# A change to a kernel

A Trainium2 kernel in Tile. Each change is traced through the code before it is run; then its result is given, and at the end why.

## The inputs

From the reference program:

~~~python
kernel_name = 'mk_seq_preln_d2_jaxref_r8_d3afc8'
~~~

The reference program's inputs, by name, type and shape:

~~~text
L0_attn_x: float32 [8, 512, 128]
L0_attn_wq: float32 [128, 16, 64]
L0_attn_bq: float32 [16, 64]
L0_attn_wk: float32 [128, 16, 64]
L0_attn_bk: float32 [16, 64]
L0_attn_wv: float32 [128, 16, 64]
L0_attn_bv: float32 [16, 64]
L0_attn_wo: float32 [16, 64, 128]
L0_attn_bo: float32 [128]
L0_ffn_w_gate: float32 [352, 128]
L0_ffn_w_up: float32 [352, 128]
L0_ffn_w_down: float32 [128, 352]
L1_attn_Wq: float32 [128, 16, 8]
L1_attn_Wk: float32 [128, 16, 8]
L1_attn_Wv: float32 [128, 16, 8]
L1_attn_Wout: float32 [16, 8, 128]
L1_ffn_norm_w: float32 [128]
L1_ffn_w1: float32 [512, 128]
L1_ffn_w3: float32 [512, 128]
L1_ffn_w2: float32 [128, 512]
L1_ffn_gate_w: float32 [8, 128]
L1_ffn_a1: float32 [8, 16, 128]
L1_ffn_b1: float32 [8, 512, 16]
L1_ffn_a3: float32 [8, 16, 128]
L1_ffn_b3: float32 [8, 512, 16]
L1_ffn_a2: float32 [8, 16, 512]
L1_ffn_b2: float32 [8, 128, 16]
~~~

## The kernel

This version passes the check below. Parts that the changes do not touch are left out, as marked.

~~~python
from contextlib import ExitStack
import concourse.bass as bass
import concourse.tile as tile
from concourse import mybir
from concourse._compat import with_exitstack
from concourse.bass import ts
from concourse.masks import make_identity
F32 = mybir.dt.float32
F32R = mybir.dt.float32r
BF16 = mybir.dt.bfloat16
U32 = mybir.dt.uint32
AF = mybir.ActivationFunctionType
ALU = mybir.AluOpType
AX = mybir.AxisListType
P = 128
NB = 8
S = 512
NT = S // P
D = 128
HD0 = 1024
NC0 = HD0 // P
FF = 352
FP = 384
NF0 = FP // P
H1 = 16
NG = 4
E = 8
R = 16
FM = 512
NFM = FM // P
VW = 10
NEG = -1.0e30
class View:
    def __init__(self, buf, shape, path=()):
        self.buf, self.shape, self.path = buf, tuple(shape), path
    def _new(self, shape, *step):
        return View(self.buf, shape, (*self.path, step))
    def __getitem__(self, key):
        keys = key if isinstance(key, tuple) else (key,)
        shape, at = [], 0
        for k in keys:
            n = self.shape[at]
            if isinstance(k, slice):
                shape.append(len(range(*k.indices(n))))
            elif not isinstance(k, int):
                shape.append(k.size)
            at += 1
        return self._new((*shape, *self.shape[at:]), "__getitem__", (key,), {})
    def rearrange(self, pattern, **sizes):
        left, right = pattern.split("->")
        asked, at = dict(sizes), 0
        for group in _groups(left):
            n, free = self.shape[at], []
            for name in group:
                if name in sizes:
                    n //= sizes[name]
                else:
                    free.append(name)
            for name in free:
                sizes[name] = n
            at += 1
        shape = []
        for group in _groups(right):
            n = 1
            for name in group:
                n *= sizes[name]
            shape.append(n)
        return self._new(shape, "rearrange", (pattern,), asked)
    def unsqueeze(self, d):
        return self._new((*self.shape[:d], 1, *self.shape[d:]), "unsqueeze", (d,), {})
    def to_broadcast(self, shape):
        return self._new(shape, "to_broadcast", (list(shape),), {})
    def bitcast(self, dtype):
        return self._new(self.shape, "bitcast", (dtype,), {})
    def real(self):
        v = self.buf.place
        for name, a, k in self.path:
            v = getattr(v, name)(*a, **k)
        return v
def _groups(side):
    out, inside = [], None
    for word in side.replace("(", " ( ").replace(")", " ) ").split():
        if word == "(":
            inside = []
        elif word == ")":
            out.append(inside)
            inside = None
        elif inside is None:
            out.append([word])
        else:
            inside.append(word)
    return out
class Buf:
    def __init__(self, tag=None, place=None):
        self.tag, self.place = tag, place
        self.writer, self.readers = None, []
        self.first, self.users = None, {}
class Step:
    def __init__(self, number, engine, lane):
        self.number, self.engine, self.rank, self.lane = number, engine, 0.0, lane
        self.calls, self.needs, self.takes, self.uses = [], {}, [], {}
        self.cost, self.slow = 0.0, 0.0
        self.start = self.end = None
class Plan:
    HOP = {"tensor": 0.25, "vector": 0.12, "scalar": 0.12, "gpsimd": 0.15, "sync": 0.2}
    def __init__(self, nc):
        self.nc, self.steps, self.open = nc, [], None
        self.lane, self.tags = None, {}
        self.engines = {n: Engine(self, n) for n in (*self.HOP, "either")}
    def tag(self, name, places):
        self.tags[name] = list(places)
    def tile(self, tag, shape):
        buf = Buf(tag)
        place = self.tags[tag][0]
        v = View(buf, place.shape)
        whole = list(place.shape[1:])
        n, have = 1, 1
        for s in shape[1:]:
            n *= s
        for s in whole:
            have *= s
        if list(shape[1:]) != whole:
            if len(whole) > 1:
                names = " ".join(f"a{i}" for i in range(len(whole)))
                v = v.rearrange(f"p {names} -> p ({names})")
            if n != have:
                v = v[:, 0:n]
            if len(shape) > 2:
                names = [f"b{i}" for i in range(len(shape) - 1)]
                v = v.rearrange(
                    f"p ({' '.join(names)}) -> p {' '.join(names)}", **dict(zip(names, shape[1:]))
                )
        return v[0 : shape[0]] if shape[0] != P else v
    def fixed(self, place):
        return View(Buf(place=place), place.shape)
    def one_go(self):
        return OneGo(self)
    def together(self):
        return Together(self)
    def span(self, lane, low, high):
        return Span(self, lane, low, high)
    def add(self, engine, method, a, k):
        step = self.open
        if step is None:
            step = Step(len(self.steps), engine, self.lane)
            self.steps.append(step)
        elif step.engine is None:
            step.engine = engine
        assert step.engine == engine
        out = [k["out"]] if "out" in k else [a[0]]
        ins = [x for x in (*a[0 if "out" in k else 1 :], *k.values()) if isinstance(x, View)]
        if k.get("accum_out") is not None:
            out.append(k["accum_out"])
        step.calls.append((method, a, k))
        fast = "vector" if engine == "either" else engine
        if method is not None:
            step.cost += cost(fast, method, out[0], ins, a, k)
        if engine == "either":
            step.slow += cost("gpsimd", method, out[0], ins, a, k)
        for v in ins:
            if all(v is not o for o in out) and isinstance(v, View):
                self.reads(step, v.buf)
        for v in out:
            if isinstance(v, View):
                self.writes(step, v.buf)
    def reads(self, step, buf):
        assert buf.writer is not None or buf.tag is None
        if buf.writer is not None and buf.writer is not step:
            step.needs[buf.writer] = True
        buf.readers.append(step)
        self.used(step, buf)
    def writes(self, step, buf):
        for s in (buf.writer, *buf.readers):
            if s is not None and s is not step:
                step.needs[s] = True
        buf.writer, buf.readers = step, []
        if buf.first is None and buf.tag is not None:
            buf.first = step
            step.takes.append(buf)
        self.used(step, buf)
    def used(self, step, buf):
        buf.users[step] = True
        step.uses[buf] = True
    def ordered(self):
# ... lines 185 to 197 left out
        for s in self.steps:
            if not left[s]:
                waiting[s.engine].append(s)
        turns = {}
        for s in sorted(self.steps, key=lambda s: (s.rank, s.number), reverse=True):
# ... lines 203 to 207 left out
        while done < len(self.steps):
            for e in self.HOP:
                while busy[e] <= now:
                    best, kept = None, set()
                    shared = waiting["either"] if e in ("vector", "gpsimd") else []
                    ready = [s for s in (*waiting[e], *shared) if ready_at[s] <= now]
                    for s in sorted(ready, key=lambda s: (s.rank, s.number)):
# ... lines 215 to 243 left out
                    for n in then[s]:
# ... lines 245 to 247 left out
                        if not left[n]:
                            waiting[n.engine].append(n)
            times = [t for t, _, _ in ends if t > now]
            times += [busy[e] for e in self.HOP if busy[e] > now]
# ... lines 252 to 267 left out
    def issue(self):
        for s in self.ordered():
            for b in s.takes:
                b.place = self.tags[b.tag][self.slots[b]]
            e = getattr(self.nc, s.engine)
            for method, a, k in s.calls:
                if method is None:
                    continue
                a = [x.real() if isinstance(x, View) else x for x in a]
                k = {n: x.real() if isinstance(x, View) else x for n, x in k.items()}
                getattr(e, method)(*a, **k)
class OneGo:
    def __init__(self, plan):
        self.plan = plan
    def __enter__(self):
        p = self.plan
        assert p.open is None
        p.open = Step(len(p.steps), None, p.lane)
        p.steps.append(p.open)
    def __exit__(self, *_):
        self.plan.open = None
class Together:
    def __init__(self, plan):
        self.plan = plan
    def __enter__(self):
        self.first = len(self.plan.steps)
    def __exit__(self, *_):
        some = self.plan.steps[self.first :]
        for s in some[1:]:
            for n in s.needs:
                if n not in some:
                    some[0].needs[n] = True
class Span:
    def __init__(self, plan, lane, low, high):
        self.plan, self.lane, self.low, self.high = plan, lane, low, high
    def __enter__(self):
        self.plan.lane = self.lane
        self.first = len(self.plan.steps)
    def __exit__(self, *_):
        steps = self.plan.steps[self.first :]
        total, done = sum(s.cost for s in steps) or 1.0, 0.0
        for s in steps:
            s.rank = self.low + (self.high - self.low) * done / total
            done += s.cost
class Nc:
    def __init__(self, plan):
        for name, engine in plan.engines.items():
            setattr(self, name, engine)
class Engine:
    def __init__(self, plan, name):
        self.plan, self.name = plan, name
    def __getattr__(self, method):
        return lambda *a, **k: self.plan.add(self.name, method, a, k)
def _free(v):
    n = 1
    for s in v.shape[1:]:
        n *= s
    return n
def cost(engine, method, out, ins, a, k):
    n = _free(out)
    wide = max([n] + [_free(v) for v in ins])
    if engine == "tensor":
        if method == "transpose":
            return 0.17
        lhs, rhs = (list(a) + [k.get("lhsT"), k.get("rhs")])[1:3]
        rows, cols, n = lhs.shape[0], _free(lhs), _free(rhs)
        if BF16 in (getattr(lhs, "dtype", None), getattr(rhs, "dtype", None)):
            return 0.08
        if rows < 64:
            return 0.12 + n * 0.25e-3
        if cols < 64:
            return 0.04 + n * 0.48e-3
        return 0.03 + n * 2.1e-3
    if engine == "vector":
        if method == "reciprocal":
            return 0.06 + n * 6.42e-3
        if method == "tensor_scalar":
            return 0.15 + n * 0.6e-3
        if method == "bn_stats":
            return 0.28
        return 0.15 + wide * 1.07e-3
    if engine == "scalar":
        at_each = [k.get(w) for w in ("bias", "scale")]
        return 0.16 + wide * 0.83e-3 + sum(
            t for v, t in zip(at_each, (0.1, 0.13)) if v is not None and not isinstance(v, float)
        )
    if engine == "gpsimd":
        if method == "affine_select":
            return 0.45
        if method == "memset":
            return 0.15
        if k.get("op") == ALU.pow or ALU.pow in a:
            return 1.15
        return 0.12 + n * 2.4e-3
    return 0.66
LANES = ("linear", "fp4", "attention", "experts")
SBUF = (
    ("x", [P, NT, D], 5, F32),
    *((f"st {lane}", [P, NT, 6], 1, F32) for lane in LANES),
    *((f"mv {lane}", [P, NT, 2], 2, F32) for lane in LANES),
    *((f"s4 {lane}", [P, NT], 12, F32) for lane in LANES),
    ("s1", [P, 1], 8, F32),
    ("xn", [P, NT, D], 1, F32),
    ("xnT", [P, S], 1, F32),
    ("ex", [P, S], 3, F32),
    ("kf", [P, S], 2, F32),
    ("qf", [P, S], 5, F32),
    ("v", [P, S], 2, F32),
    ("z", [P, S], 2, F32),
    ("wk_o", [P, D], 5, F32),
    ("xf", [P, NT, D], 2, F32),
    ("xfT", [P, S], 1, F32),
    ("half", [P, 512], 2, F32),
    ("sc", [P, 44], 4, F32),
    ("qa", [P, 704], 2, F32),
    ("h", [P, 2, FF], 2, F32),
    ("hq", [P, 2, FP], 2, F32),
    ("hqT", [P, NF0, P], 2, F32),
    ("xa", [P, NT, D], 1, F32),
    ("xr", [P, NT, D], 1, F32),
    ("xaT", [P, S], 1, F32),
    ("qk", [P, 2, S], 2, F32R),
    ("on", [P, NT, D], 1, F32),
    ("oT", [P, NT, P], 1, F32),
    ("mx", [P, NT, 4], 3, F32),
    ("m2", [P, NT, 4, 2], 2, F32R),
    ("mr", [8, S], 1, F32R),
    ("rz", [P, NT * 4], 2, F32),
    ("pr", [P, 2, S], 4, F32),
    ("tT", [P, S], 1, F32),
    ("pb", [P, NT, E], 1, F32),
    ("mk", [P, 2, S], 1, BF16),
    ("top", [P, 2, NT], 1, F32),
# ... lines 401 to 408 left out
def block_kernel(
    ctx: ExitStack,
    tc: tile.TileContext,
    x: bass.AP,
    wq: bass.AP,
# ... lines 414 to 438 left out
):
    dev = tc.nc
    plan = Plan(dev)
    PSUM = bass.MemoryType.PSUM
    const = ctx.enter_context(tc.tile_pool(name="const", bufs=1))
    sums = ctx.enter_context(tc.tile_pool(name="sums", bufs=1, space=PSUM))
    def places(name, shape, count, dtype=F32, pool=None):
        plan.tag(name, [
            (pool or const).tile(list(shape), dtype, name=f"{name}_{i}", tag=f"{name}_{i}")
            for i in range(count)
        ])
    places("pair", [P, 2, 512], 2, pool=sums)
    places("mid", [P, 512], 1, pool=sums)
    places("ahead", [P, 512], 3, pool=sums)
    for name, shape, count, dtype in SBUF:
        places(name, shape, count, dtype)
    def load(name, src, queue=dev.sync):
        t = const.tile(list(src.shape), F32, name=name, tag=name)
        queue.dma_start(t, src)
        return t
    def load_x(b):
        t = plan.tile("x", [P, NT, D])
        if b == 0:
            plan.add("sync", None, (t,), {})
        else:
            plan.engines["sync"].dma_start(t, x[b].rearrange("(t p) d -> p t d", p=P))
        return t
    dev.sync.dma_start(plan.tags["x"][0], x[0].rearrange("(t p) d -> p t d", p=P))
    bqkv_sb = load("bqkv_sb", bqkv)
    wk_sb = load("wk_sb", wk)
    wv_sb = load("wv_sb", wv)
    wq_sb = load("wq_sb", wq)
    wo_sb = load("wo_sb", wo.rearrange("(c p) o -> p c o", p=P), dev.scalar)
    bo_sb = load("bo_sb", bo.rearrange("(o i) -> o i", i=1), dev.scalar)
    wst = plan.tags["um"][0].rearrange("p a b s -> p (a b s)")[:, 0 : 3 * NF0 * D].rearrange(
        "p (i c d) -> p i c d", i=3, c=NF0
    )
    dev.gpsimd.memset(wst[:, 0:2, 2, :], 0.0)
    dev.gpsimd.memset(wst[:, 2, 2, :], 0.0)
    for i, w in enumerate((w_gate, w_up)):
        dev.sync.dma_start(wst[:, i, 0:2, :], w[0:256].rearrange("(c p) d -> p c d", p=P))
        dev.sync.dma_start(wst[0:96, i, 2, :], w[256:FF])
    dev.sync.dma_start(wst[:, 2].rearrange("p c d -> p (c d)")[:, 0:FF], w_down)
    wide = plan.tags["act"][0].rearrange("p i (h c) -> p i h c", c=32)
    for i, w in enumerate((aq, ak)):
        dev.sync.dma_start(wide[:, i], w.rearrange("d (h c) -> d h c", c=32))
    aqk_sb = const.tile([P, 2, H1, 8], F32, name="aqk_sb", tag="aqk_sb")
    dev.gpsimd.tensor_copy(aqk_sb, wide[:, :, :, 0:8])
    aq_sb, ak_sb = (aqk_sb[:, i].rearrange("p h c -> p (h c)") for i in range(2))
    av_sb = load("av_sb", av)
# ... lines 489 to 501 left out
    ident = const.tile([P, P], F32, name="ident", tag="ident")
    make_identity(dev, ident)
    ident16 = const.tile([P, P], BF16, name="ident16", tag="ident16")
    dev.vector.tensor_copy(ident16, ident)
    mask_q = const.tile([P, P], BF16, name="mask_q", tag="mask_q")
    dev.gpsimd.memset(mask_q, 0.0)
    dev.gpsimd.affine_select(
        out=mask_q, in_=mask_q, pattern=[[-1, P]], compare_op=ALU.is_ge,
        fill=NEG, base=0, channel_multiplier=1,
    )
    neghalf = const.tile([P, NT], F32, name="neghalf", tag="neghalf")
    dev.gpsimd.memset(neghalf, -0.5)
    rank = const.tile([P, NT, E], F32, name="rank", tag="rank")
    for e in range(E):
        dev.gpsimd.memset(rank[:, :, e : e + 1], float(E - e))
    bqk1_sb = const.tile([P, 2, NC0], F32, name="bqk1_sb", tag="bqk1_sb")
    dev.vector.tensor_scalar(bqk1_sb, bqkv_sb[:, 0:2, :], 1.0, None, ALU.add)
    eps_sb = const.tile([P, 1], F32, name="eps_sb", tag="eps_sb")
    dev.gpsimd.memset(eps_sb, 1e-6)
    vas = [const.tile([P, NT, H1, VW], F32, name=f"va{i}", tag=f"va{i}") for i in range(2)]
    for t in vas:
        dev.gpsimd.memset(t, 0.0)
        dev.gpsimd.memset(t[:, :, :, 8:9], 1.0)
    NKT = 4
    kTs = [const.tile([P, S], F32R, name=f"kT{i}", tag=f"kT{i}") for i in range(NKT)]
    qTs = [const.tile([P, S], F32R, name=f"qT{i}", tag=f"qT{i}") for i in range(NKT)]
    for t in kTs:
        dev.vector.tensor_scalar(t, wq_sb[:, 0:S], 0.0, 1.0, ALU.mult, ALU.add)
    wT = const.tile([P, 3, NF0, P], F32, name="wT", tag="wT")
    nc = Nc(plan)
    vas = [plan.fixed(t) for t in vas]
    kTs = [plan.fixed(t) for t in kTs]
    qTs = [plan.fixed(t) for t in qTs]
    wT = plan.fixed(wT)
    memory = ctx.enter_context(tc.tile_pool(name="memory", bufs=1, space=bass.MemoryType.DRAM))
    stacks = [
        plan.fixed(memory.tile([2, 4, P, S], F32, name=f"stacks{i}", tag=f"stacks{i}"))
        for i in range(2)
    ]
    wst = plan.fixed(wst)
    one_go, together, new = plan.one_go, plan.together, plan.tile
    xs = {}
    def rsqrt_plus(src, eps):
        t = new(f"s4 {plan.lane}", [P, NT])
        nc.vector.tensor_scalar(t, src, eps, None, ALU.add)
        o = new(f"s4 {plan.lane}", [P, NT])
        nc.gpsimd.tensor_tensor(o, t, neghalf, ALU.pow)
        return o
    def ln_stats(xt):
        st = new(f"st {plan.lane}", [P, NT, 6])
        mv = new(f"mv {plan.lane}", [P, NT, 2])
        for t in range(NT):
            nc.vector.bn_stats(st[:, t, :], xt[:, t, :])
        for t in range(NT):
            nc.vector.bn_aggr(mv[:, t, :], st[:, t, :])
        return mv, rsqrt_plus(mv[:, :, 1], 1e-5)
    def ln_apply(dst, xt, mv, rstd):
        off = new(f"s4 {plan.lane}", [P, NT])
        nc.vector.scalar_tensor_tensor(off, mv[:, :, 0], -1.0, rstd, ALU.mult, ALU.mult)
        for t in range(NT):
            nc.scalar.activation(
                dst[:, t, :], xt[:, t, :], AF.Identity,
                bias=off[:, t : t + 1], scale=rstd[:, t : t + 1],
            )
    def transposed(src, n, tag):
        pt = new(tag, [P, 512])
        with one_go():
            for t in range(n):
                nc.tensor.transpose(pt[:, ts(t, P)], src[:, t, :], ident)
        return pt[:, 0 : n * P]
    def normed_T(xt, tag, xn_tag, xnT_tag):
        xn = new(xn_tag, [P, NT, D])
        ln_apply(xn, xt, *ln_stats(xt))
        xnT = new(xnT_tag, [P, S])
        nc.scalar.copy(xnT, transposed(xn, NT, tag))
        return xnT
    def swish(dst, gate, up):
        half = new("half", [P, up.shape[1]])
        nc.scalar.activation(dst, gate, AF.Tanh, scale=0.5)
        nc.scalar.activation(half, up, AF.Copy, scale=0.5)
        nc.vector.scalar_tensor_tensor(dst, dst, 1.0, gate, ALU.add, ALU.mult)
        nc.either.tensor_tensor(dst, dst, half, ALU.mult)
    def linear_attention(b):
        xnT = normed_T(xs[b], "ahead", "xn", "xnT")
        def feature(c, i, w, tag, **accum):
            pw = new("ahead", [P, S])
            nc.tensor.matmul(pw, w[:, ts(c, P)], xnT, start=True, stop=True)
            ex, f = new("ex", [P, S]), new(tag, [P, S])
            nc.scalar.activation(ex, pw, AF.Exp, bias=bqkv_sb[:, i, c : c + 1])
            nc.scalar.activation(f, pw, AF.Identity, bias=bqk1_sb[:, i, c : c + 1])
            nc.vector.tensor_scalar(ex, ex, -1.0, 1.0, ALU.add, ALU.add)
            nc.vector.scalar_tensor_tensor(f, ex, 1.0, f, ALU.min, ALU.max, **accum)
            return f
        def products(c):
            ks, kv = new("s1", [P, 1]), new("s1", [P, 1])
            kf = feature(c, 1, wk_sb, "kf", accum_out=ks)
            pw = new("ahead", [P, S])
            nc.tensor.matmul(pw, wv_sb[:, ts(c, P)], xnT, start=True, stop=True)
            v = new("v", [P, S])
            nc.scalar.activation(v, pw, AF.Identity, bias=bqkv_sb[:, 2, c : c + 1])
            qf = feature(c, 0, wq_sb, "qf")
            z = new("z", [P, S])
            nc.scalar.activation(z, qf, AF.Identity, bias=eps_sb, scale=ks)
            nc.vector.scalar_tensor_tensor(v, v, 1.0, kf, ALU.mult, ALU.mult, accum_out=kv)
            for part in (slice(0, 256), slice(256, S)):
                nc.vector.reciprocal(z[:, part], z[:, part])
            nc.either.tensor_tensor(qf, qf, z, ALU.mult)
            wk_o = new("wk_o", [P, D])
            nc.scalar.activation(wk_o, wo_sb[:, c, :], AF.Copy, scale=kv)
            return wk_o, qf
        y = new("qf", [P, S])
        for half in range(2):
            pairs = [products(c) for c in range(4 * half, 4 * half + 4)]
            po = new("ahead", [P, S])
            with together():
                for i, (wk_o, qz) in enumerate(pairs):
                    nc.tensor.matmul(po, wk_o, qz, start=(i == 0), stop=(i == 3))
            if half == 0:
                nc.scalar.activation(y, po, AF.Identity, bias=bo_sb)
            else:
                nc.vector.tensor_tensor(y, po, y, ALU.add)
        g = new("z", [P, S])
        nc.scalar.activation(g, y, AF.Square)
        nc.vector.tensor_scalar(g, g, 0.044715, 1.0, ALU.mult, ALU.add)
        nc.either.tensor_tensor(g, g, y, ALU.mult)
        nc.scalar.activation(g, g, AF.Tanh, scale=0.7978845608028654)
        nc.vector.scalar_tensor_tensor(g, g, 1.0, y, ALU.add, ALU.mult)
        pt = transposed(g.rearrange("p (t d) -> p t d", t=NT), NT, "ahead")
        xf = xs[b].rearrange("p t d -> p (t d)")
        nc.vector.scalar_tensor_tensor(xf, pt, 0.5, xf, ALU.mult, ALU.add)
    def quantised(dst, src):
        rows = dst.shape[1]
        n = src.shape[1]
        nb = n // 16
# ... lines 636 to 639 left out
        m = new("qa", [P, n])
        nc.vector.tensor_reduce(sc, src3, AX.X, ALU.max, apply_absolute_value=True)
        nc.vector.tensor_scalar(sc, sc, 1.0 / 6.0, 1e-12, ALU.mult, ALU.max)
        nc.vector.reciprocal(rs, sc)
        nc.vector.tensor_scalar(rs, rs, 1.0 - 2.0 ** -24, None, ALU.mult)
        nc.either.tensor_tensor(
            a.rearrange("p (k i) -> p k i", i=16), src3,
            rs.unsqueeze(2).to_broadcast([P, nb, 16]), ALU.mult,
        )
        nc.vector.tensor_scalar(
# ... lines 650 to 661 left out
    def fp4_weights():
        for i in range(3):
            wqt = new("hq", [P, NF0, D])
            quantised(
                wqt.rearrange("p (w c) (k i) -> p w (c k) i", w=1, i=16),
                wst[:, i].rearrange("p c d -> p (c d)"),
            )
            nc.scalar.copy(
                wT[:, i].rearrange("p c m -> p (c m)"), transposed(wqt, NF0, "ahead")
            )
    def fp4_feed_forward(b):
# ... lines 673 to 680 left out
        for half in range(2):
            h = new("h", [P, 2, FF])
            for j in range(2):
                t = 2 * half + j
                pgu = [new("ahead", [P, FF]) for _ in range(2)]
                with one_go():
                    for i in range(2):
                        nc.tensor.matmul(
                            pgu[i], xqT[:, ts(t, P)],
                            wT[:, i].rearrange("p c m -> p (c m)")[:, 0:FF],
                            start=True, stop=True,
                        )
                swish(h[:, j, :], *pgu)
            hq = new("hq", [P, 2, FP])
            nc.gpsimd.memset(hq[:, :, FF:FP], 0.0)
            quantised(
                hq[:, :, 0:FF].rearrange("p t (k i) -> p t k i", i=16),
# ... lines 698 to 700 left out
            for j in range(2):
                hqT = new("hqT", [P, NF0, P])
                nc.scalar.copy(
                    hqT.rearrange("p c m -> p (c m)"),
                    transposed(
                        hq[:, j, :].rearrange("p (c m) -> p c m", c=NF0), NF0, "ahead"
                    ),
                )
                hqTs.append(hqT)
            pd = new("ahead", [P, 2, D])
            with together():
                for j in range(2):
                    for c in range(NF0):
                        nc.tensor.matmul(
                            pd[:, j, :], hqTs[j][:, c, :], wT[:, 2, c, :],
                            start=(c == 0), stop=(c == NF0 - 1),
                        )
            some = xs[b][:, 2 * half : 2 * half + 2, :]
            nc.vector.tensor_tensor(some, pd, some, ALU.add)
    def projected(b):
        xnT = normed_T(xs[b], "mid", "xa", "xaT")
        pqk = new("pair", [P, 2, S])
        nc.tensor.matmul(pqk[:, 0, :], aq_sb, xnT, start=True, stop=True)
        nc.tensor.matmul(pqk[:, 1, :], ak_sb, xnT, start=True, stop=True)
        upper, lower = new("qk", [P, 2, S]), new("qk", [P, 2, S])
        nc.scalar.copy(upper, pqk)
        nc.vector.tensor_tensor(lower, pqk, upper.bitcast(F32), ALU.subtract)
        pv = new("mid", [P, S])
        with one_go():
            for t in range(NT):
                nc.tensor.matmul(
                    pv[:, ts(t, P)], xnT[:, ts(t, P)], av_sb, start=True, stop=True
                )
        nc.scalar.copy(
            vas[b % 2].rearrange("p t h c -> p (t h) c")[:, :, 0:8],
            pv.rearrange("p (k c) -> p k c", c=8),
        )
        for c in range(4):
            with one_go():
                for which, half in enumerate((c // 2, c % 2)):
                    nc.sync.dma_start(
                        stacks[b % 2][which, c], (upper, lower)[half].bitcast(F32)[:, which, :]
                    )
    def duo(ts_, n, i):
        return ts_[(2 * n + i) % NKT]
    def duo(ts_, n, i):
        return ts_[(2 * n + i) % NKT]
    def spread(n):
        rows = 32 * (n % NG)
        for i in range(2):
            with one_go():
                for h in range(2):
                    mine = slice(rows + 16 * i + 8 * h, rows + 16 * i + 8 * h + 8)
                    for which, dst in enumerate((qTs, kTs)):
                        nc.sync.dma_start(
                            duo(dst, n, i).bitcast(F32)[64 * h : 64 * h + 32, :],
                            stacks[n // NG % 2][which, :, mine, :],
                        )
    def largest(n, t, i, mx):
        w = (t + 1) * P
        psc = new("pair", [P, 2, 512])
        with one_go():
            for h in range(2):
                rows = slice(64 * h, 64 * h + 32)
                nc.tensor.matmul(
                    psc[:, h, 0:w], duo(qTs, n, i)[rows, ts(t, P)], duo(kTs, n, i)[rows, 0:w],
                    start=True, stop=False,
                )
            for h in range(2):
                nc.tensor.matmul(psc[:, h, ts(t, P)], ident16, mask_q, start=False, stop=True)
        nc.vector.tensor_reduce(
            mx[:, t, 2 * i : 2 * i + 2], psc[:, :, 0:w], AX.X, ALU.max, negate=True
        )
    def to_queries(n, mx):
        m2 = new("m2", [P, NT, 4, 2])
        nc.vector.tensor_copy(m2[:, :, :, 0], mx)
        nc.vector.tensor_tensor(m2[:, :, :, 1], mx, m2.bitcast(F32)[:, :, :, 0], ALU.subtract)
        pt = new("mid", [P, S])
        with one_go():
            for t in range(NT):
                nc.tensor.transpose(
                    pt[0:8, ts(t, P)], m2.bitcast(F32)[:, t].rearrange("p j k -> p (j k)"), ident
                )
        mr = new("mr", [8, S])
        nc.scalar.copy(mr, pt[0:8, :])
        with one_go():
            for j in range(4):
                h = j % 2
                nc.sync.dma_start(
                    duo(qTs, n, j // 2).bitcast(F32)[64 * h + 32 : 64 * h + 34, :],
                    mr.bitcast(F32)[2 * j : 2 * j + 2, :],
                )
    def scores(n, t, i):
        w = S - t * P
        psc = new("pair", [P, 2, 512])
        with one_go():
            for h in range(2):
                rows = slice(64 * h, 64 * h + 34)
                nc.tensor.matmul(
                    psc[:, h, 0:w], duo(kTs, n, i)[rows, ts(t, P)],
                    duo(qTs, n, i)[rows, t * P : S], start=True, stop=True,
                )
        pr = new("pr", [P, 2, S])
        nc.scalar.activation(pr[:, :, 0:w], psc[:, :, 0:w], AF.Exp, scale=8.0 ** -0.5)
        nc.gpsimd.affine_select(
            out=pr[:, :, 0:P], in_=pr[:, :, 0:P], pattern=[[0, 2], [1, P]],
            compare_op=ALU.is_ge, fill=0.0, base=0, channel_multiplier=-1,
        )
        return pr
    def group(n, on):
        b, g = n // NG, n % NG
        more = n + 1 < NG * NB
        if more:
            begin(n + 1)
            mx = new("mx", [P, NT, 4])
        po = new("mid", [P, S])
        for t in range(NT):
            prs = []
            for i in range(2):
                if more:
                    largest(n + 1, t, i, mx)
                prs.append(scores(n, t, i))
            with one_go():
                for j in range(4):
                    nc.tensor.matmul(
                        po[32 * j : 32 * j + VW, t * P : S], vas[b % 2][:, t, 4 * g + j, :],
                        prs[j // 2][:, j % 2, 0 : S - t * P],
                        start=(t == 0), stop=(t == NT - 1),
                    )
        if more:
            to_queries(n + 1, mx)
        oT = new("oT", [P, NT, P])
        nc.scalar.copy(oT.rearrange("p t q -> p (t q)"), po)
        pt = transposed(oT, NT, "mid").rearrange("p (k c) -> p k c", c=32)
        rz = new("rz", [P, NT * 4])
        nc.vector.reciprocal(rz, pt[:, :, 8])
        nc.vector.tensor_tensor(
            on.rearrange("p t (h c) -> p t h c", c=8)[:, :, 4 * g : 4 * g + 4, :],
            pt.rearrange("p (t j) c -> p t j c", t=NT)[:, :, :, 0:8],
            rz.rearrange("p (t j) -> p t j", t=NT).unsqueeze(3).to_broadcast([P, NT, 4, 8]),
            ALU.mult,
        )
    def to_model(b, on):
        onT = new("oT", [P, NT, P]).rearrange("p t q -> p (t q)")
        nc.scalar.copy(onT, transposed(on, NT, "mid"))
        pa = new("mid", [P, NT, D])
        with one_go():
            for t in range(NT):
                nc.tensor.matmul(
                    pa[:, t, :], onT[:, ts(t, P)], aout_sb, start=True, stop=True
                )
        nc.vector.tensor_tensor(xs[b], pa, xs[b], ALU.add)
    def begin(n):
        if n % NG == 0:
            projected(n // NG)
        spread(n)
    def causal_attention(b):
        on = new("on", [P, NT, D])
        for n in range(NG * b, NG * b + NG):
            group(n, on)
        to_model(b, on)
    def first_maxima():
        begin(0)
        mx = new("mx", [P, NT, 4])
        for t in range(NT):
            for i in range(2):
                largest(0, t, i, mx)
        to_queries(0, mx)
    given = {}
    def routed(b):
        mv, rstd = ln_stats(xs[b])
        ms = new(f"s4 {plan.lane}", [P, NT])
        nc.vector.tensor_tensor(ms, rstd, rstd, ALU.mult)
        nc.vector.tensor_tensor(ms, ms, mv[:, :, 1], ALU.mult)
        rr = rsqrt_plus(ms, 1e-6)
        nc.vector.tensor_tensor(rr, rr, rstd, ALU.mult)
        nx = new("xr", [P, NT, D])
        ln_apply(nx, xs[b], mv, rr)
        tT = new("tT", [P, S])
        nc.scalar.activation(tT, transposed(nx, NT, "ahead"), AF.Copy, scale=nw_sb)
        pg = new("ahead", [P, NT, E])
        with one_go():
            for t in range(NT):
                nc.tensor.matmul(pg[:, t, :], tT[:, ts(t, P)], gw_sb, start=True, stop=True)
        def per_expert(v):
            return v.unsqueeze(2).to_broadcast([P, NT, E])
        def reduced(src, op):
            o = new(f"s4 {plan.lane}", [P, NT])
            nc.vector.tensor_reduce(o, src, AX.X, op)
            return o
        pb = new("pb", [P, NT, E])
        nc.vector.tensor_tensor(pb, pg, per_expert(reduced(pg, ALU.max)), ALU.subtract)
        nc.scalar.activation(pb, pb, AF.Exp)
        gs = reduced(pb, ALU.add)
        nc.vector.reciprocal(gs, gs)
        nc.vector.tensor_tensor(pb, pb, per_expert(gs), ALU.mult)
        mk = new("mk", [P, 2, S])
        top = new("top", [P, 2, NT])
        for k in range(2):
            nc.vector.tensor_reduce(top[:, k, :], pb, AX.X, ALU.max)
            oh = new("oh", [P, NT, E])
            nc.vector.tensor_tensor(oh, pb, per_expert(top[:, k, :]), ALU.is_equal)
            nc.vector.tensor_tensor(oh, oh, rank, ALU.mult)
            nc.vector.tensor_tensor(oh, oh, per_expert(reduced(oh, ALU.max)), ALU.is_equal)
            if k == 0:
                nc.vector.scalar_tensor_tensor(pb, oh, -2.0, pb, ALU.mult, ALU.add)
# ... lines 907 to 971 left out
        for half in range(2):
# ... lines 973 to 1016 left out
    def heads(w):
        z = np.zeros((D, H1, 32), w.dtype)
        z[:, :, :8] = w
        return z.reshape(D, H1 * 32)
    bias = np.stack([v[f"L0_attn_b{c}"].reshape(NC0, P).T for c in "qkv"], axis=1)
# ... lines 1022 to 1051 left out
def kernel(**inputs):
# ... lines 1053 to 1057 left out
    for i, a in enumerate(_laid_out(inputs)):
        a = np.ascontiguousarray(a)
        arrays[f"in_{i}"] = a
        args.append(
            nc.dram_tensor(f"in_{i}", a.shape, mybir.dt.from_np(a.dtype), kind="ExternalInput").ap()
        )
    args.append(nc.dram_tensor("out_0", (NB, S, D), F32, kind="ExternalOutput").ap())
# ... lines 1065 to 1068 left out
~~~

## The check

Each version is built for the chip and then run in the instruction-level simulator with its race detector on. The run must end, and the outputs must be finite and agree with the reference within bounds. A version can fail by a data race, a semaphore race, a deadlock, NaN or inf, wrong values, a read of memory that it has not written, or a refusal by the build. The simulator fills memory that was never written with NaN and refuses most reads of bytes that still belong to an earlier tile. Tile gives a tile its slot at its first write; tiles of one tag take their slots in the order in which the code first writes them, while other ready work may be reordered; a deadlock over slots is found when the kernel is built.

## Change 1, to the kernel above

~~~diff
--- before.py
+++ after.py
@@ -102,7 +102,7 @@
         self.cost, self.slow = 0.0, 0.0
         self.start = self.end = None
 class Plan:
-    HOP = {"tensor": 0.25, "vector": 0.12, "scalar": 0.12, "gpsimd": 0.15, "sync": 0.2}
+    HOP = {"tensor": 0.1, "vector": 0.1, "scalar": 0.1, "gpsimd": 0.1, "sync": 0.2}
     def __init__(self, nc):
         self.nc, self.steps, self.open = nc, [], None
         self.lane, self.tags = None, {}
@@ -318,6 +318,7 @@
         self.plan, self.name = plan, name
     def __getattr__(self, method):
         return lambda *a, **k: self.plan.add(self.name, method, a, k)
+DENSE = 1.1
 def _free(v):
     n = 1
     for s in v.shape[1:]:
@@ -328,52 +329,57 @@
     wide = max([n] + [_free(v) for v in ins])
     if engine == "tensor":
         if method == "transpose":
-            return 0.17
+            return 0.12
         lhs, rhs = (list(a) + [k.get("lhsT"), k.get("rhs")])[1:3]
         rows, cols, n = lhs.shape[0], _free(lhs), _free(rhs)
         if BF16 in (getattr(lhs, "dtype", None), getattr(rhs, "dtype", None)):
             return 0.08
-        if rows < 64:
-            return 0.12 + n * 0.25e-3
+        if rows == 32:
+            return 0.055 + n * 0.125e-3
+        if rows <= 64:
+            return 0.09 + n * 0.25e-3
+        if n < 16:
+            return 0.2
         if cols < 64:
-            return 0.04 + n * 0.48e-3
-        return 0.03 + n * 2.1e-3
+            return 0.035 + n * 0.42e-3
+        return DENSE * (0.04 + n * 1.66e-3)
     if engine == "vector":
         if method == "reciprocal":
-            return 0.06 + n * 6.42e-3
+            return 0.06 + n * 6.3e-3
         if method == "tensor_scalar":
-            return 0.15 + n * 0.6e-3
+            return 0.14 + n * 0.57e-3
         if method == "bn_stats":
-            return 0.28
-        return 0.15 + wide * 1.07e-3
+            return 0.21
+        return 0.12 + wide * 1.05e-3
     if engine == "scalar":
         at_each = [k.get(w) for w in ("bias", "scale")]
-        return 0.16 + wide * 0.83e-3 + sum(
-            t for v, t in zip(at_each, (0.1, 0.13)) if v is not None and not isinstance(v, float)
+        return 0.13 + wide * 0.79e-3 + sum(
+            t for v, t in zip(at_each, (0.05, 0.1)) if v is not None and not isinstance(v, float)
         )
     if engine == "gpsimd":
         if method == "affine_select":
-            return 0.45
+            return 0.42
         if method == "memset":
-            return 0.15
+            return 0.12
         if k.get("op") == ALU.pow or ALU.pow in a:
             return 1.15
-        return 0.12 + n * 2.4e-3
-    return 0.66
+        return 0.1 + n * 2.3e-3
+    return 0.62
 LANES = ("linear", "fp4", "attention", "experts")
 SBUF = (
     ("x", [P, NT, D], 5, F32),
     *((f"st {lane}", [P, NT, 6], 1, F32) for lane in LANES),
     *((f"mv {lane}", [P, NT, 2], 2, F32) for lane in LANES),
-    *((f"s4 {lane}", [P, NT], 12, F32) for lane in LANES),
+    *((f"s4 {lane}", [P, NT], 10, F32) for lane in LANES),
     ("s1", [P, 1], 8, F32),
     ("xn", [P, NT, D], 1, F32),
     ("xnT", [P, S], 1, F32),
-    ("ex", [P, S], 3, F32),
+    ("ex", [P, S], 2, F32),
     ("kf", [P, S], 2, F32),
     ("qf", [P, S], 5, F32),
     ("v", [P, S], 2, F32),
-    ("z", [P, S], 2, F32),
+    ("z", [P, S], 3, F32),
+    ("r", [P, S], 1, F32),
     ("wk_o", [P, D], 5, F32),
     ("xf", [P, NT, D], 2, F32),
     ("xfT", [P, S], 1, F32),
@@ -389,9 +395,9 @@
     ("qk", [P, 2, S], 2, F32R),
     ("on", [P, NT, D], 1, F32),
     ("oT", [P, NT, P], 1, F32),
-    ("mx", [P, NT, 4], 3, F32),
-    ("m2", [P, NT, 4, 2], 2, F32R),
-    ("mr", [8, S], 1, F32R),
+    ("mx", [P, 4, NT], 2, F32),
+    ("m2", [P, 4, 2, NT], 2, F32R),
+    ("mr", [32, P], 2, F32R),
     ("rz", [P, NT * 4], 2, F32),
     ("pr", [P, 2, S], 4, F32),
     ("tT", [P, S], 1, F32),
@@ -514,8 +520,6 @@
     rank = const.tile([P, NT, E], F32, name="rank", tag="rank")
     for e in range(E):
         dev.gpsimd.memset(rank[:, :, e : e + 1], float(E - e))
-    bqk1_sb = const.tile([P, 2, NC0], F32, name="bqk1_sb", tag="bqk1_sb")
-    dev.vector.tensor_scalar(bqk1_sb, bqkv_sb[:, 0:2, :], 1.0, None, ALU.add)
     eps_sb = const.tile([P, 1], F32, name="eps_sb", tag="eps_sb")
     dev.gpsimd.memset(eps_sb, 1e-6)
     vas = [const.tile([P, NT, H1, VW], F32, name=f"va{i}", tag=f"va{i}") for i in range(2)]
@@ -525,8 +529,9 @@
     NKT = 4
     kTs = [const.tile([P, S], F32R, name=f"kT{i}", tag=f"kT{i}") for i in range(NKT)]
     qTs = [const.tile([P, S], F32R, name=f"qT{i}", tag=f"qT{i}") for i in range(NKT)]
-    for t in kTs:
-        dev.vector.tensor_scalar(t, wq_sb[:, 0:S], 0.0, 1.0, ALU.mult, ALU.add)
+    for some, value in ((kTs, 1.0), (qTs[1::2], 0.0)):
+        for t in some:
+            dev.vector.tensor_scalar(t, wq_sb[:, 0:S], 0.0, value, ALU.mult, ALU.add)
     wT = const.tile([P, 3, NF0, P], F32, name="wT", tag="wT")
     nc = Nc(plan)
     vas = [plan.fixed(t) for t in vas]
@@ -583,35 +588,44 @@
         nc.either.tensor_tensor(dst, dst, half, ALU.mult)
     def linear_attention(b):
         xnT = normed_T(xs[b], "ahead", "xn", "xnT")
-        def feature(c, i, w, tag, **accum):
+        def elu(c, i, w, tag, **accum):
             pw = new("ahead", [P, S])
             nc.tensor.matmul(pw, w[:, ts(c, P)], xnT, start=True, stop=True)
             ex, f = new("ex", [P, S]), new(tag, [P, S])
             nc.scalar.activation(ex, pw, AF.Exp, bias=bqkv_sb[:, i, c : c + 1])
-            nc.scalar.activation(f, pw, AF.Identity, bias=bqk1_sb[:, i, c : c + 1])
-            nc.vector.tensor_scalar(ex, ex, -1.0, 1.0, ALU.add, ALU.add)
-            nc.vector.scalar_tensor_tensor(f, ex, 1.0, f, ALU.min, ALU.max, **accum)
+            nc.scalar.activation(f, pw, AF.Relu, bias=bqkv_sb[:, i, c : c + 1])
+            nc.vector.scalar_tensor_tensor(f, ex, -1.0, f, ALU.add, ALU.min, **accum)
             return f
-        def products(c):
+        def features(c):
             ks, kv = new("s1", [P, 1]), new("s1", [P, 1])
-            kf = feature(c, 1, wk_sb, "kf", accum_out=ks)
+            kf = elu(c, 1, wk_sb, "kf", accum_out=ks)
+            nc.vector.tensor_scalar(ks, ks, float(S), None, ALU.add)
             pw = new("ahead", [P, S])
             nc.tensor.matmul(pw, wv_sb[:, ts(c, P)], xnT, start=True, stop=True)
             v = new("v", [P, S])
             nc.scalar.activation(v, pw, AF.Identity, bias=bqkv_sb[:, 2, c : c + 1])
-            qf = feature(c, 0, wq_sb, "qf")
+            nc.vector.scalar_tensor_tensor(v, kf, 1.0, v, ALU.add, ALU.mult, accum_out=kv)
+            qf = elu(c, 0, wq_sb, "qf")
+            nc.vector.tensor_scalar(qf, qf, 1.0, None, ALU.add)
             z = new("z", [P, S])
             nc.scalar.activation(z, qf, AF.Identity, bias=eps_sb, scale=ks)
-            nc.vector.scalar_tensor_tensor(v, v, 1.0, kf, ALU.mult, ALU.mult, accum_out=kv)
-            for part in (slice(0, 256), slice(256, S)):
-                nc.vector.reciprocal(z[:, part], z[:, part])
-            nc.either.tensor_tensor(qf, qf, z, ALU.mult)
             wk_o = new("wk_o", [P, D])
             nc.scalar.activation(wk_o, wo_sb[:, c, :], AF.Copy, scale=kv)
-            return wk_o, qf
+            return qf, z, wk_o
+        def products(c):
+            (q0, z0, w0), (q1, z1, w1) = features(c), features(c + 1)
+            r = new("r", [P, S])
+            nc.either.tensor_tensor(r, z0, z1, ALU.mult)
+            nc.either.tensor_tensor(q0, q0, z1, ALU.mult)
+            nc.either.tensor_tensor(q1, q1, z0, ALU.mult)
+            for part in (slice(0, 256), slice(256, S)):
+                nc.vector.reciprocal(r[:, part], r[:, part])
+            nc.either.tensor_tensor(q0, q0, r, ALU.mult)
+            nc.either.tensor_tensor(q1, q1, r, ALU.mult)
+            return [(w0, q0), (w1, q1)]
         y = new("qf", [P, S])
         for half in range(2):
-            pairs = [products(c) for c in range(4 * half, 4 * half + 4)]
+            pairs = [*products(4 * half), *products(4 * half + 2)]
             po = new("ahead", [P, S])
             with together():
                 for i, (wk_o, qz) in enumerate(pairs):
@@ -718,14 +732,14 @@
             some = xs[b][:, 2 * half : 2 * half + 2, :]
             nc.vector.tensor_tensor(some, pd, some, ALU.add)
     def projected(b):
-        xnT = normed_T(xs[b], "mid", "xa", "xaT")
+        xnT = normed_T(xs[b], "ahead", "xa", "xaT")
         pqk = new("pair", [P, 2, S])
         nc.tensor.matmul(pqk[:, 0, :], aq_sb, xnT, start=True, stop=True)
         nc.tensor.matmul(pqk[:, 1, :], ak_sb, xnT, start=True, stop=True)
         upper, lower = new("qk", [P, 2, S]), new("qk", [P, 2, S])
         nc.scalar.copy(upper, pqk)
         nc.vector.tensor_tensor(lower, pqk, upper.bitcast(F32), ALU.subtract)
-        pv = new("mid", [P, S])
+        pv = new("ahead", [P, S])
         with one_go():
             for t in range(NT):
                 nc.tensor.matmul(
@@ -743,8 +757,8 @@
                     )
     def duo(ts_, n, i):
         return ts_[(2 * n + i) % NKT]
-    def duo(ts_, n, i):
-        return ts_[(2 * n + i) % NKT]
+    def stack(i, h):
+        return slice(64 * h + 32 * i, 64 * h + 32 * i + 32)
     def spread(n):
         rows = 32 * (n % NG)
         for i in range(2):
@@ -753,49 +767,53 @@
                     mine = slice(rows + 16 * i + 8 * h, rows + 16 * i + 8 * h + 8)
                     for which, dst in enumerate((qTs, kTs)):
                         nc.sync.dma_start(
-                            duo(dst, n, i).bitcast(F32)[64 * h : 64 * h + 32, :],
+                            duo(dst, n, i).bitcast(F32)[stack(i, h), :],
                             stacks[n // NG % 2][which, :, mine, :],
                         )
-    def largest(n, t, i, mx):
+    def largest(n, t, mx):
         w = (t + 1) * P
-        psc = new("pair", [P, 2, 512])
+        pscs = [new("pair", [P, 2, 512]) for _ in range(2)]
         with one_go():
-            for h in range(2):
-                rows = slice(64 * h, 64 * h + 32)
-                nc.tensor.matmul(
-                    psc[:, h, 0:w], duo(qTs, n, i)[rows, ts(t, P)], duo(kTs, n, i)[rows, 0:w],
-                    start=True, stop=False,
-                )
-            for h in range(2):
-                nc.tensor.matmul(psc[:, h, ts(t, P)], ident16, mask_q, start=False, stop=True)
-        nc.vector.tensor_reduce(
-            mx[:, t, 2 * i : 2 * i + 2], psc[:, :, 0:w], AX.X, ALU.max, negate=True
+            for i, psc in enumerate(pscs):
+                for h in range(2):
+                    rows = stack(i, h)
+                    nc.tensor.matmul(
+                        psc[:, h, 0:w], duo(qTs, n, i)[rows, ts(t, P)],
+                        duo(kTs, n, i)[rows, 0:w], start=True, stop=False,
+                    )
+            for psc in pscs:
+                for h in range(2):
+                    nc.tensor.matmul(
+                        psc[:, h, ts(t, P)], ident16, mask_q, start=False, stop=True
+                    )
+        for i, psc in enumerate(pscs):
+            nc.vector.tensor_reduce(
+                mx[:, 2 * i : 2 * i + 2, t], psc[:, :, 0:w], AX.X, ALU.max, negate=True
+            )
+    def to_queries(n, mx):
+        m2 = new("m2", [P, 4, 2, NT])
+        nc.vector.tensor_copy(m2[:, :, 0, :], mx)
+        nc.vector.tensor_tensor(m2[:, :, 1, :], mx, m2.bitcast(F32)[:, :, 0, :], ALU.subtract)
+        pt = new("ahead", [P, S])
+        nc.tensor.transpose(
+            pt[0:32, 0:P], m2.bitcast(F32).rearrange("p j k t -> p (j k t)"), ident
         )
-    def to_queries(n, mx):
-        m2 = new("m2", [P, NT, 4, 2])
-        nc.vector.tensor_copy(m2[:, :, :, 0], mx)
-        nc.vector.tensor_tensor(m2[:, :, :, 1], mx, m2.bitcast(F32)[:, :, :, 0], ALU.subtract)
-        pt = new("mid", [P, S])
-        with one_go():
-            for t in range(NT):
-                nc.tensor.transpose(
-                    pt[0:8, ts(t, P)], m2.bitcast(F32)[:, t].rearrange("p j k -> p (j k)"), ident
-                )
-        mr = new("mr", [8, S])
-        nc.scalar.copy(mr, pt[0:8, :])
+        mr = new("mr", [32, P])
+        nc.scalar.copy(mr, pt[0:32, 0:P])
         with one_go():
             for j in range(4):
-                h = j % 2
+                i, h = j // 2, j % 2
+                row = 64 * h + 32 * (1 - i)
                 nc.sync.dma_start(
-                    duo(qTs, n, j // 2).bitcast(F32)[64 * h + 32 : 64 * h + 34, :],
-                    mr.bitcast(F32)[2 * j : 2 * j + 2, :],
+                    duo(qTs, n, i).bitcast(F32)[row : row + 2, :],
+                    mr.bitcast(F32)[8 * j : 8 * j + 8, :],
                 )
     def scores(n, t, i):
         w = S - t * P
         psc = new("pair", [P, 2, 512])
         with one_go():
             for h in range(2):
-                rows = slice(64 * h, 64 * h + 34)
+                rows = slice(64 * h, 64 * h + (64 if i else 34))
                 nc.tensor.matmul(
                     psc[:, h, 0:w], duo(kTs, n, i)[rows, ts(t, P)],
                     duo(qTs, n, i)[rows, t * P : S], start=True, stop=True,
@@ -812,14 +830,12 @@
         more = n + 1 < NG * NB
         if more:
             begin(n + 1)
-            mx = new("mx", [P, NT, 4])
+            mx = new("mx", [P, 4, NT])
         po = new("mid", [P, S])
         for t in range(NT):
-            prs = []
-            for i in range(2):
-                if more:
-                    largest(n + 1, t, i, mx)
-                prs.append(scores(n, t, i))
+            if more:
+                largest(n + 1, t, mx)
+            prs = [scores(n, t, i) for i in range(2)]
             with one_go():
                 for j in range(4):
                     nc.tensor.matmul(
@@ -831,7 +847,7 @@
             to_queries(n + 1, mx)
         oT = new("oT", [P, NT, P])
         nc.scalar.copy(oT.rearrange("p t q -> p (t q)"), po)
-        pt = transposed(oT, NT, "mid").rearrange("p (k c) -> p k c", c=32)
+        pt = transposed(oT, NT, "ahead").rearrange("p (k c) -> p k c", c=32)
         rz = new("rz", [P, NT * 4])
         nc.vector.reciprocal(rz, pt[:, :, 8])
         nc.vector.tensor_tensor(
@@ -842,8 +858,8 @@
         )
     def to_model(b, on):
         onT = new("oT", [P, NT, P]).rearrange("p t q -> p (t q)")
-        nc.scalar.copy(onT, transposed(on, NT, "mid"))
-        pa = new("mid", [P, NT, D])
+        nc.scalar.copy(onT, transposed(on, NT, "ahead"))
+        pa = new("ahead", [P, NT, D])
         with one_go():
             for t in range(NT):
                 nc.tensor.matmul(
@@ -861,10 +877,9 @@
         to_model(b, on)
     def first_maxima():
         begin(0)
-        mx = new("mx", [P, NT, 4])
+        mx = new("mx", [P, 4, NT])
         for t in range(NT):
-            for i in range(2):
-                largest(0, t, i, mx)
+            largest(0, t, mx)
         to_queries(0, mx)
     given = {}
     def routed(b):
~~~

### Trace

**Step 1. Hunks in order.**
- `HOP`, `DENSE` and the `cost` constants change. These are planning numbers only.
- `SBUF`: `s4` 12→10, `ex` 3→2, `z` 2→3, new `r` [P,S] ×1. `mx` becomes [P,4,NT] ×2, `m2` becomes [P,4,2,NT], and `mr` becomes [32,P] ×2.
- `bqk1_sb` is removed. Odd `qTs` are set to 0.0 and all `kTs` stay at 1.0.
- Linear attention: `elu`, `features`, and `products` over two chunks with one shared reciprocal.
- `projected`: the transpose and `pv` move from PSUM tag `mid` to `ahead`.
- `stack(i, h)` moves the rows of `spread` and `largest`. `largest` takes both `pair` tiles.
- `to_queries`: one transpose in `ahead`, rows 0:32, with new DMA shapes.
- `scores`: 64 rows when i=1.
- `group`, `to_model`: their transposes and `pa` move from `mid` to `ahead`. `po` stays in `mid`.

**Step 2. Does the new elu agree?** `f = relu(x+b)`, then `min(ex - 1, f)`. For x+b=2 this is min(6.39, 2)=2, and for x+b=-1 it is min(-0.63, 0)=-0.63. The feature is that plus 1. `accum_out=ks` sums the elu alone, and `tensor_scalar(ks, ks, float(S), ...)` adds the missing 512. `v` uses `(kf + 1) * v`, and `qf` gets its own +1 before `z` reads it. The algebra matches the old feature.

**Step 3. Shared reciprocal.** r=z0·z1, q0←q0·z1, q1←q1·z0, r←1/r, then q0·r=q0/z0 and q1·r=q1/z1. `r` is first written by the product, so both reciprocal parts have data. For `Plan.writes`, an in-place operand still needs the buffer's last writer, so q0's second product follows its first. With z in the thousands, r's product stays far from overflow.

**Step 4. Slots of the linear lane.** Half 0 takes four `qf` for q0..q3 and the fifth for `y`, which is first written from `po`. Half 1's first q reuses q0's slot after the `po` matmuls, which of the `qf` tiles need only q0..q3. Two `z` are alive per `products` call against 3 slots, `r` needs one, and `ex` needs one per elu. `s1` takes two per chunk of 8. No printed chain holds one of these while waiting for itself. The last chunk pair behaves the same, and `g` takes a `z` afterwards.

**Step 5. `s4` at 10.** One printed `ln_stats`/`ln_apply` chain holds t, rstd and off. With two `mv` slots that is about six. `routed` holds a few more, but part of it and of `ordered` is left out. The printed part gives no cycle.

**Step 6. Query and key rows.** For i=0, data sits at 64h..64h+31 and the maxima at 64h+32, 64h+33, since `row = 64*h + 32*(1-i)`. `scores` reads 34 rows. For i=1, data sits at 64h+32..64h+63, the maxima at 64h and 64h+1, and `scores` reads 64 rows. Are the 30 rows between defined? `duo` gives i=1 only tiles 1 and 3. `qTs[1::2]` was zeroed by `tensor_scalar(t, wq_sb[:, 0:S], 0.0, value, ...)`, and kT there is 1.0. They add 0·1. The maxima rows multiply ones. This closes.

**Step 7. Matmuls in `largest`.** The four 32-row products start at partitions 0, 64, 32, 96, all legal row-tile starts by the Trainium skill's TensorE page. Each writes its own bank: two `pair` tiles of two banks. At t=0, w=128 and the mask covers 0:128. At t=3, w=512 and the mask covers 384:512, after `start=True` wrote 0:512. The step takes two buffers of one tag, as `pgu` already does with `ahead`, inside one step. The two reductions free them separately and need only `mx`, so nothing circular is printed.

**Step 8. Maxima layout.** `mx[:, 2*i : 2*i + 2, t]` is [P,2], matching the reduction. All 16 entries are filled over t=0..3 and i=0,1. Transposed row number is 8j+4k+t. Rows 8j..8j+7 of 128 elements in row order are k=0 with 512 queries, then k=1 with 512, which is what [2,512] at the destination wants. Each side has 1024 elements and each keeps its own partition dimension first. `spread` similarly gives [4,8,512] to [32,512]. `mr` is filled from `pt[0:32, 0:P]`, all written by the transpose.

**Step 9. PSUM tags after the move.** `pair` has 4 banks, `mid` 1, `ahead` 3, making 8. `pgu` takes two `ahead` in one step, and the other printed users take one each and are drained by a copy or reduction. No printed user holds one `ahead` while asking for another.

**Step 10. Who writes `mid` now?** The only printed remaining use is `po = new("mid", [P, S])` in `group`. Its matmuls write `po[32 * j : 32 * j + VW, t * P : S]` with VW=10. For j=0..3 these are partitions 0–9, 32–41, 64–73 and 96–105. At t=0 columns 0:512 are covered with `start=True`; t=3 adds to 384:512. Partitions 10–31, 42–63, 74–95 and 106–127 get nothing from any t. The Trainium skill's PSUM page says inactive partitions of a written quadrant have the bit set but the data untouched, so they are not filled by the matmul.

Who reads them? `nc.scalar.copy(oT.rearrange("p t q -> p (t q)"), po)` reads all 128 partitions by 512 columns. In the old version this was defined at n=0. `first_maxima` runs `projected(0)`, whose `transposed(xn, NT, "mid")` wrote [128, 512] of the same physical `mid_0`, and `pv` then wrote it all again. The later `po` merely overlaid 40 partitions on those finite bytes.

After the change, the transpose, `pv`, `to_queries`, and the transposes and `pa` of the group and model steps are all in `ahead`. `mid_0` is one fixed place, so no rotation supplies old data, and `places` only allocates. At n=0 the copy therefore meets 88 never-written partitions. Groups 1 to 31 repeat it, since nothing fills them later.

**Step 11. Could anything close step 10?** The vector reads take only columns 0–7 and 8 of each 32, so the junk is not wanted, but the copy itself reads it before that selection. `ident` then transposes it too. Omitted parts of the expert and fp4 code could name `mid`; that is not visible. The printed lines of those lanes use `ahead`.

**Step 12. Weighing.** The row swap, shared reciprocal and maxima layout hold. The step 10 fault does not depend on the schedule: every order has the first `po` copy reading PSUM bytes that no printed instruction writes. The NaN fill would carry on from there, but the unwritten read comes first. The forecast is a failure at the `oT` copy of group 0.

Verdict before the run: it reads memory that it has not written, or goes out of bounds (chance of passing: 8 in 100).

### Result

The version read memory that it had not written, or went out of bounds.

~~~text
RuntimeError: Attempt to read data for psum tensor mid_0_63 (id: 3) accessed memory that's partially uninitialized
~~~

## Trying a fix

Step 10 found this fault. The message's `mid_0_63` is the single `mid` place, `mid_0`; `po` writes ten partitions of each 32, and the `oT` copy reads all 128. One repair is to define the other 88 once, since nothing spoils them later.

~~~diff
--- before.py
+++ after.py
@@ -530,5 +530,5 @@
     kTs = [const.tile([P, S], F32R, name=f"kT{i}", tag=f"kT{i}") for i in range(NKT)]
     qTs = [const.tile([P, S], F32R, name=f"qT{i}", tag=f"qT{i}") for i in range(NKT)]
-    for some, value in ((kTs, 1.0), (qTs[1::2], 0.0)):
+    for some, value in ((kTs, 1.0), (qTs[1::2], 0.0), (plan.tags["mid"], 0.0)):
         for t in some:
             dev.vector.tensor_scalar(t, wq_sb[:, 0:S], 0.0, value, ALU.mult, ALU.add)
~~~

The setup loop now fills `mid_0`, [128, 512] in F32, with finite zeros before any planned step. The first `po` products overwrite only their own rows and later groups keep the rest, so each `oT` copy reads defined bytes. No space is added, and the move to `ahead` stays. The new write is one Vector operation on PSUM, of the form that the setup loop already used on the `kTs` and `qTs`. The main risk is a hidden second fault, in values or in the left-out lanes. Chance of passing: 88 in 100.

The patched version passed the check.

The run confirms that defining `mid_0` once, before the planned steps, is enough; the patched version was not run on a chip. The patch cures the fault: the 88 partitions now hold zeros, and the moves to `ahead` stay. The fill reads `wq_sb`, so it waits for that load, as the `kTs` fills do. A plain Vector memset of the place, right after `places("mid", ...)`, would avoid that wait. That left-out lines never write `mid` is likely, not shown.

## Why change 1 failed

The deciding rule is the stated check: memory that was never written may as a rule not be read. The Trainium skill's PSUM page adds that a matmul leaves the data of a written quadrant's inactive partitions untouched.

Before the change, `projected(0)` protected the copy: `normed_T(xs[b], "mid", ...)` and `pv = new("mid", [P, S])` had each filled all 128 partitions of the same place.

Chip effect is unclear. By the same page a core keeps what the previous kernel left in PSUM. The result uses only columns 0 to 8 of each 32, but the junk enters the TensorE transpose, and whether a leftover NaN could spread there was not tested.

The trace in hindsight. The forecast was right, and step 10 decided it. The result settles step 11's doubt about left-out users of `mid`: none had filled it before the read.

Step 9 is false in "the other printed users take one each and are drained by a copy or reduction": `pd` and `pa` are drained by `tensor_tensor` adds, the features' `pw` by activations. The verdict did not rest on it.

Step 3's "z in the thousands" is a guess. Step 5 leaned on the left-out parts of `routed` and `ordered`, and its doubt about ten `s4` slots is answered by the failed version already: it was built with the same count and reached the simulator.

To carry over. When a change moves users of a fixed PSUM place to another tag, compare the bytes, partitions and columns alike, that the remaining users write with the bytes that they read, since a departed full-size write may have been what defined the rest.
